# First version of a raw-Bass kernel: top-k mask search for the next batch overlapped with a routed FFN on the current one, five hand-synchronised engines

A Trainium2 kernel in raw Bass, reviewed for correctness before it was run.

## The reference

~~~python
import numpy as np
import jax
import jax.numpy as jnp
def _softmax(x, axis=-1):
    return jax.nn.softmax(x, axis=axis)
def _gelu(x):
    return jax.nn.gelu(x, approximate=True)
def _silu(x):
    return jax.nn.silu(x)
def _sigmoid(x):
    return jax.nn.sigmoid(x)
def _layernorm(x, axis=-1, eps=1e-05):
    m = jnp.mean(x, axis=axis, keepdims=True)
    v = jnp.var(x, axis=axis, keepdims=True)
    return (x - m) / jnp.sqrt(v + eps)
def _scatter_add(tgt, idx, src, axis=0):
    return tgt.at[idx].add(src)
def _segment_sum(src, seg, n):
    return jax.ops.segment_sum(src, seg, n)
kernel_name = 'mk_adaln_ffn_d1_seqx_r2_c25687'
def setup_inputs(seed: int=0):
    np.random.seed(seed)
    _w = jnp.asarray
    def _rec_inputs():
        import jax
        import jax.numpy as jnp
        _rk = jax.random.key(seed)
        x = 8.748e-05 + 1 * jax.random.normal(jax.random.fold_in(_rk, 1), (4, 1024, 1024), jnp.float32)
        _lenS = 1024 - jax.random.randint(jax.random.fold_in(_rk, 7), (4,), 0, max(1, 1024 // 4) + 1, jnp.int32)
        _lenS2 = 1024 - jax.random.randint(jax.random.fold_in(_rk, 8), (4,), 0, max(1, 1024 // 4) + 1, jnp.int32)
        fside_BxSx1_0 = -0.00499425 + 1.0058 * jax.random.normal(jax.random.fold_in(_rk, 11), (4, 1024, 1), jnp.float32)
        cond_2048 = 0.00513981 + 1.0024 * jax.random.normal(jax.random.fold_in(_rk, 12), (4, 1024), jnp.float32)
        return (x, fside_BxSx1_0, cond_2048)
    x, fside_BxSx1_0, cond_2048 = _rec_inputs()
    def _L0_cond_setup():
        import jax, jax.numpy as jnp
        import numpy as np
        G, N, K = (16, 1024, 10240)
        key = jax.random.key(seed)
        k1, k2, k3 = jax.random.split(key, 3)
        return {'emb_s': jax.random.normal(k1, (G, N, 1), dtype=jnp.float32), 'emb_t': jax.random.normal(k2, (G, 1, N), dtype=jnp.float32), 'attention_weights': jax.random.normal(k3, (G, N, N), dtype=jnp.float32), 'k': K}
    _L0_cond_all = _L0_cond_setup()
    _L0_cond_in = {k: v for k, v in _L0_cond_all.items() if k in ()}
    del _L0_cond_all
    def _L0_ffn_setup():
        import jax, jax.numpy as jnp
        import numpy as np
        B, S, H = (4, 1024, 1024)
        E = 8
        F = H // E
        TOPK = 2
        LORA_R = 16
        LORA_SCALE = 1.0
        key = jax.random.key(seed)
        ks = jax.random.split(key, 7)
        x = jax.random.normal(ks[0], (B, S, H), dtype=jnp.float32)
        G = jax.random.normal(ks[1], (H, E), dtype=jnp.float32)
        gate_w = jax.random.normal(ks[2], (E, F, H), dtype=jnp.float32) * np.float32(np.sqrt(2.0 / H))
        up_w = jax.random.normal(ks[3], (E, F, H), dtype=jnp.float32) * np.float32(np.sqrt(2.0 / H))
        down_w = jax.random.normal(ks[4], (E, H, F), dtype=jnp.float32) * np.float32(np.sqrt(2.0 / F))
        lora_A = jax.random.normal(ks[5], (E, LORA_R, H), dtype=jnp.float32) * np.float32(np.sqrt(2.0 / H))
        lora_B = jax.random.normal(ks[6], (E, H, LORA_R), dtype=jnp.float32) * np.float32(np.sqrt(2.0 / LORA_R))
        return {'x': x, 'G': G, 'gate_w': gate_w, 'up_w': up_w, 'down_w': down_w, 'lora_A': lora_A, 'lora_B': lora_B}
    _L0_ffn_all = _L0_ffn_setup()
    _L0_ffn_in = {k: v for k, v in _L0_ffn_all.items() if k in ('G', 'gate_w', 'up_w', 'down_w', 'lora_A', 'lora_B')}
    del _L0_ffn_all
    return {'x': x, 'fside_BxSx1_0': fside_BxSx1_0, 'cond_2048': cond_2048, 'L0_ffn_G': _L0_ffn_in['G'], 'L0_ffn_gate_w': _L0_ffn_in['gate_w'], 'L0_ffn_up_w': _L0_ffn_in['up_w'], 'L0_ffn_down_w': _L0_ffn_in['down_w'], 'L0_ffn_lora_A': _L0_ffn_in['lora_A'], 'L0_ffn_lora_B': _L0_ffn_in['lora_B']}
def reference(x, fside_BxSx1_0, cond_2048, L0_ffn_G, L0_ffn_gate_w, L0_ffn_up_w, L0_ffn_down_w, L0_ffn_lora_A, L0_ffn_lora_B):
    import jax
    import jax.numpy as jnp
    def _L0_cond_ref(emb_s, emb_t, attention_weights, k):
        import jax, jax.numpy as jnp
        import numpy as np
        G, N, K = (16, 1024, 10240)
        g, n = (emb_s.shape[0], emb_s.shape[1])
        adj = emb_s * emb_t
        att = jax.nn.softmax(attention_weights, axis=-1) * (1.0 / np.sqrt(n).astype(np.float32))
        adj = adj * att
        diag = jnp.arange(n)
        adj = adj.at[:, diag, diag].set(-jnp.inf)
        flat = adj.reshape(g, n * n)
        _, idx = jax.lax.top_k(flat, k)
        rows = jnp.arange(g)[:, None]
        out = jnp.zeros((g, n * n), dtype=adj.dtype).at[rows, idx].set(1.0)
        return out.reshape(g, n, n)
    def _L0_ffn_ref(x, G, gate_w, up_w, down_w, lora_A, lora_B):
        import jax, jax.numpy as jnp
        import numpy as np
        B, S, H = (4, 1024, 1024)
        E = 8
        F = H // E
        TOPK = 2
        LORA_R = 16
        LORA_SCALE = 1.0
        scores = jax.nn.softmax(jnp.einsum('bsh,he->bse', x, G), axis=-1)
        value, indices = jax.lax.top_k(scores, TOPK)
        onehot = jax.nn.one_hot(indices, E, dtype=value.dtype)
        w = jnp.einsum('bsk,bske->bse', value, onehot)
        gate = jax.nn.silu(jnp.einsum('bsh,efh->bsef', x, gate_w))
        up = jnp.einsum('bsh,efh->bsef', x, up_w)
        gated = gate * up
        out = jnp.einsum('bsef,bse,ehf->bsh', gated, w, down_w)
        lr = jnp.einsum('bsh,erh->bser', x, lora_A)
        out = out + LORA_SCALE * jnp.einsum('bser,bse,ehr->bsh', lr, w, lora_B)
        return out
    x = x + _L0_ffn_ref(_L0_cond_ref(fside_BxSx1_0, cond_2048[:, None, :], x, 10240), L0_ffn_G, L0_ffn_gate_w, L0_ffn_up_w, L0_ffn_down_w, L0_ffn_lora_A, L0_ffn_lora_B)
    return x
_drawn_inputs = setup_inputs
def setup_inputs(seed=0):
    import zlib
    import numpy as np
    out = dict(_drawn_inputs(seed))
    spreads = {}
    factors = {'L0_ffn_gate_w': 2.778, 'L0_ffn_up_w': 2.766, 'L0_ffn_down_w': 2.764}
    for name, (base, spread) in spreads.items():
        noise = np.random.default_rng([zlib.crc32(name.encode()), seed]).standard_normal(out[name].shape)
        drawn = base * np.exp(spread * noise) if base else spread * noise
        out[name] = jnp.asarray(drawn.astype(out[name].dtype))
    for name, factor in factors.items():
        out[name] = (out[name] * factor).astype(out[name].dtype)
    return out
~~~

## The kernel

A first version; none has passed the check yet.

The kernel builds a 0/1 mask per batch by searching for the threshold that keeps 10240 scaled softmax entries, then runs a top-2 routed FFN plus a LoRA term on that mask and adds the residual. The gate, up and LoRA A weights are split once into fp16 high and low parts, transposed on the tensor engine and kept in SBUF. While the FFN of batch b runs, the vector and scalar engines count entries for batch b+1 between FFN slots, and LoRA is treated as a ninth slot beside the eight experts. Ordering between the engines is by explicit semaphores with closed-form counts, in the FFN per batch, half and slot.

~~~python
from contextlib import ExitStack
import concourse.bass as bass
from concourse import mybir
ALU = mybir.AluOpType
ACT = mybir.ActivationFunctionType
AX = mybir.AxisListType
F32 = mybir.dt.float32
F16 = mybir.dt.float16
BF16 = mybir.dt.bfloat16
I32 = mybir.dt.int32
U32 = mybir.dt.uint32
P = 128
K_TOP = 10240
SEARCH_STEPS = 10
DVE_COLS = 3072
GUESS = 7.17
SLOPE = 1.3 / 1.92
FLT_TINY = 2.0 ** -100
W_LIFT = 2.0 ** 14
TO_POWER = 2.0 ** 23 + 1.0
ROUTE_LIFT = 2.0 ** 12
def build(nc, x, side, cond, G, gate_w, up_w, down_w, lora_A, lora_B, out):
    B, S, H = x.shape
    E, F, _ = gate_w.shape
    R = lora_A.shape[1]
    C = S // P
    HT = H // P
    NJ = 2 * E + 1
    LORA = 2 * E
    NK = E + 1
    HALVES = 2
    TOK = S // HALVES
    CH = C // HALVES
    SLOTS = HALVES * NK
    N2 = H // TOK
    OUTS = C * N2
    PARTS = 3
    NV = C * S
    ACT_COLS = NV - DVE_COLS
    STEPS = SEARCH_STEPS
    ALONE = 5
    SUMS = STEPS + 2
    assert F == P and E * R == P and E == 8 and TOK == 512 and C == 8 and N2 == 2
    SLOT_SCALE = {1: (0, 1), 2: (2, 3), 3: (4, 5), 4: (6, 7)}
    SLOT_STEP = {5: 1, 6: 2, 7: 3, 8: 4}
    BANK_STEP = {0: 5, 1: 6, 2: 7, 3: 8, 4: 9, 5: 10}
    MASK_BANK, CHECK_BANK = 6, 7
    with ExitStack() as ctx:
        def sb(name, shape, dt):
            return ctx.enter_context(nc.sbuf_tensor(name, shape, dt))
        def ps(name, shape, dt=F32):
            return ctx.enter_context(nc.psum_tensor(name, shape, dt))
        def sem(name):
            return ctx.enter_context(nc.semaphore(name))
        w1_hi = sb("w1_hi", [P, HT, NJ, P], F16)
        w1_lo = sb("w1_lo", [P, HT, NJ, P], F16)
        g_parts = sb("g_parts", [P, HT, PARTS, E], BF16)
        wd = sb("wd", [P, NK, H], F32)
        maskT = sb("maskT", [P, HT, S], F16)
        mask = sb("mask", [P, NV], F16)
        v = sb("v", [P, C, S], F32)
        gated = sb("gated", [P, NK, TOK], F32)
        t_row = sb("t_row", [P, S], F32)
        stage = sb("stage", [P, 2, H], F32)
        act_out = sb("act_out", [P, 2, TOK], F32)
        ones = sb("ones", [P, P], F32)
        neg_half = sb("neg_half", [P, P], F32)
        ident = sb("ident", [P, P], F16)
        pick = sb("pick", [PARTS * E, NK, P], F16)
        wT = sb("wT", [PARTS * E, TOK], F16)
        w_parts = sb("w_parts", [P, C, PARTS, E], F16)
        small = sb("small", [P, 112], F32)
        v_flat = v[:, :, :].rearrange("p c s -> p (c s)")
        w_stage = maskT[:, :, :].rearrange("p a b -> p (a b)").bitcast(F32).rearrange(
            "p (n k) -> p n k", n=4)
        gated_flat = gated[:, :, :].rearrange("p a b -> p (a b)").bitcast(F16)
        half_hi = [gated_flat[:, i * H:(i + 1) * H] for i in range(2)]
        half_lo = [gated_flat[:, (2 + i) * H:(3 + i) * H] for i in range(2)]
        stage_flat = stage[:, :, :].rearrange("p a b -> p (a b)")
        ident32 = stage_flat[:, 0:P]
        g_raw = stage_flat[:, P:P + HT * E].rearrange("p (a e) -> p a e", a=HT)
        g_rest = stage_flat[:, 2 * P:2 * P + HT * E].rearrange("p (a e) -> p a e", a=HT)
        rt = act_out[:, :, :].rearrange("p a b -> p (a b)")
        def rt_part(i, dt=F32):
            return rt[:, i * C * E:(i + 1) * C * E].bitcast(dt).rearrange("p (c e) -> p c e", c=C)
        logits, top8, prob, onehot, rest = (rt_part(i) for i in (0, 1, 3, 4, 5))
        top_at = rt_part(2, U32)
        cells = [0]
        def cell(n=1):
            cells[0] += n
            assert cells[0] <= 112
            return small[:, cells[0] - n:cells[0]]
        descale = cell(NJ + 1)
        expert_no = cell(E)
        neg_max, row_sum, coef, side_t = cell(C), cell(C), cell(C), cell(C)
        z_route = cell(C)
        dve_cnt, act_cnt = cell(), cell()
        lo_pair, hi_pair, now_pair = cell(2), cell(2), cell(2)
        miss_pos, miss_neg = cell(2), cell(2)
        gap, width, t_sum, miss_all = cell(), cell(), cell(), cell()
        w_sum, w_c, w_d, w_scale = cell(2), cell(2), cell(2), cell(2)
        bit, code, cand, flip, keep = cell(), cell(), cell(), cell(), cell()
        part_cnt, all_cnt, eq_cnt, quota, carry, gt_all = (cell() for _ in range(6))
        neg_ones = cell()
        pg = ps("pg", [P, 2, TOK])
        pu = ps("pu", [P, 2, TOK])
        po = ps("po", [P, N2, TOK])
        pwb = ps("pwb", [P, TOK])
        pm = ps("pm", [P, TOK])
        scores = pm[:, 0:C * PARTS * E].rearrange("p (c k e) -> p c e k", c=C, k=PARTS)
        total = pm[:, 200:201]
        wT_ps = pm[0:PARTS * E, TOK // 2:TOK].bitcast(F16)
        turn_ps = pm[:, :].bitcast(F16).rearrange("p (t k) -> p t k", t=HT)
        w_banks = [b.bitcast(F16).rearrange("p (t k) -> p t k", t=HT)
                   for b in (pg[:, 0, :], pg[:, 1, :], pu[:, 0, :], pu[:, 1, :])]
        down_bank = po[:, :, :].rearrange("p a b -> p (a b)").rearrange("p (t k) -> p t k", t=HT)
        x_landed = [sem(f"x_landed{c}") for c in range(C)]
        t_landed, side_landed, g_landed = sem("t_landed"), sem("side_landed"), sem("g_landed")
        w_landed = [sem(f"w_landed{i}") for i in range(3)]
        consts_ready = sem("consts_ready")
        w_summed, w_scaled, hi_cut, w_cut = (sem(n) for n in ("w_summed", "w_scaled", "hi_cut", "w_cut"))
        w_turned, down_turned, w_stored = sem("w_turned"), sem("down_turned"), sem("w_stored")
        g_cut = sem("g_cut")
        max_ready, exp_done, v_scaled, diag_done = (
            sem(n) for n in ("max_ready", "exp_done", "v_scaled", "diag_done"))
        threshold_ready, dve_counted, act_counted, summed = (
            sem(n) for n in ("threshold_ready", "dve_counted", "act_counted", "summed"))
        mask_ready, mask_turned, maskT_ready = (sem(n) for n in ("mask_ready", "mask_turned", "maskT_ready"))
        scores_ready, logits_ready, probs_ready, route_ready, route_turned, route_stored = (
            sem(n) for n in ("scores_ready", "logits_ready", "probs_ready", "route_ready",
                             "route_turned", "route_stored"))
        gate_up_done, act_done, route_spread, gated_ready = (
            sem(n) for n in ("gate_up_done", "act_done", "route_spread", "gated_ready"))
        down_done, out_added = sem("down_done"), sem("out_added")
        residual_landed = [sem(f"residual_landed{i}") for i in range(2)]
        out_stored = [sem(f"out_stored{i}") for i in range(2)]
        x_rows = x.rearrange("b (p c) h -> b p c h", c=C)
        out_rows = out.rearrange("b (p c) h -> b p c h", c=C)
        side_rows = side.rearrange("b (p c) o -> b p (c o)", c=C)
        down_rows = down_w.rearrange("e (t p) f -> e p t f", p=P)
        lora_B_rows = lora_B.rearrange("e (t p) r -> p t e r", p=P)
        lora_A_rows = lora_A.rearrange("e r h -> (e r) h")
        def load_batch(q, n):
            q.dma_start(side_t, side_rows[n]).then_inc(side_landed, 16)
            q.dma_start(t_row[:, :], cond_rows(n)).then_inc(t_landed, 16)
            for c in range(C):
                q.dma_start(v[:, c, :], x_rows[n][:, c, :]).then_inc(x_landed[c], 16)
        def cond_rows(n):
            return cond[n].partition_broadcast(P)
        def act_counts(n, k):
            first = STEPS - ALONE
            if isinstance(n, int) and n == 0:
                return k - ALONE
            return first + STEPS * (n - 1) + k
        block = ctx.enter_context(nc.Block())
        @block.sync
        def _(sp):
            load_batch(sp, 0)
            sp.dma_start(g_raw, G.rearrange("(t p) e -> p t e", p=P)).then_inc(g_landed, 16)
            def load_weights(e, lora):
                sp.wait_ge(w_cut, 2 * e)
                if lora:
                    sp.dma_start(w_stage[:, 0, :], lora_A_rows).then_inc(w_landed[0], 16)
                else:
                    sp.dma_start(w_stage[:, 0, :], gate_w[e]).then_inc(w_landed[0], 16)
                    sp.dma_start(w_stage[:, 1, :], up_w[e]).then_inc(w_landed[1], 16)
                sp.wait_ge(down_turned, e)
                tile = w_stage[:, 2, :]
                if lora:
                    for t in range(HT):
                        sp.dma_start(tile[:, t * P:(t + 1) * P].rearrange("p (e r) -> p e r", e=E),
                                     lora_B_rows[:, t]).then_inc(w_landed[2], 16)
                else:
                    sp.dma_start(tile.rearrange("p (t f) -> p t f", t=HT),
                                 down_rows[e]).then_inc(w_landed[2], 16)
            with sp.Fori(0, E) as e:
                load_weights(e, False)
            load_weights(E, True)
            sp.wait_ge(down_turned, NK)
            sp.wait_ge(g_cut, 1)
            def body(b):
                def load_residual(i):
                    sp.dma_start(stage[:, i % 2, :], x_rows[b][:, i, :]).then_inc(
                        residual_landed[i % 2], 16)
                for i in range(2):
                    sp.wait_ge(out_stored[i], 64 * b)
                    load_residual(i)
                for i in range(C):
                    sp.wait_ge(out_added, OUTS * b + N2 * (i + 1))
                    sp.dma_start(out_rows[b][:, i, :], stage[:, i % 2, :]).then_inc(
                        out_stored[i % 2], 16)
                    if i + 2 < C:
                        sp.wait_ge(out_stored[i % 2], 64 * b + 16 * (i // 2 + 1))
                        load_residual(i + 2)
            with sp.Fori(0, B) as b:
                body(b)
            for i in range(2):
                sp.wait_ge(out_stored[i], 64 * B)
        @block.gpsimd
        def _(pool):
            nc.gpsimd.memset(ones[:, :], 1.0)
            nc.gpsimd.memset(neg_half[:, :], -0.5)
            nc.gpsimd.memset(ident[:, :], 0.0)
            nc.gpsimd.memset(neg_ones, -1.0)
            nc.gpsimd.memset(ident32, 0.0)
            nc.gpsimd.memset(pick[:, :, :], 0.0)
            nc.gpsimd.iota(expert_no.bitcast(I32), pattern=[[1, E]], base=0, channel_multiplier=0)
            pool.drain()
            for eye in (ident[:, :], ident32):
                nc.gpsimd.affine_select(out=eye, in_=eye, compare_op=ALU.not_equal, fill=1.0, base=0,
                                        pattern=[[-1, P]], channel_multiplier=1)
            for part in range(PARTS):
                eng = pick[:, 0:E, :]
                nc.gpsimd.affine_select(out=eng, in_=eng, compare_op=ALU.not_equal,
                                        fill=1.0 / ROUTE_LIFT, base=-part * E,
                                        pattern=[[-1, E], [0, P]], channel_multiplier=1)
                eng = pick[:, E, :].rearrange("p (e r) -> p e r", e=E)
                nc.gpsimd.affine_select(out=eng, in_=eng, compare_op=ALU.not_equal,
                                        fill=1.0 / ROUTE_LIFT, base=-part * E,
                                        pattern=[[-1, E], [0, R]], channel_multiplier=1)
                pool.drain()
            nc.gpsimd.tensor_copy(expert_no, expert_no.bitcast(I32))
            pool.drain()
            pool.sem_inc(consts_ready, 1)
            pool.wait_ge(g_landed, 16)
            rest_of = g_raw
            for part in range(PARTS):
                nc.gpsimd.tensor_copy(g_parts[:, :, part, :], rest_of)
                pool.drain()
                if part < PARTS - 1:
                    nc.gpsimd.tensor_tensor(g_rest, rest_of, g_parts[:, :, part, :], ALU.subtract)
                    pool.drain()
                    rest_of = g_rest
            pool.sem_inc(g_cut, 1)
            def diagonal(n):
                for c in range(C):
                    pool.wait_ge(v_scaled, C * n + c + 1)
                    nc.gpsimd.affine_select(out=v[:, c, :], in_=v[:, c, :], compare_op=ALU.not_equal,
                                            fill=float("-inf"), base=c, pattern=[[-1, S]],
                                            channel_multiplier=C).then_inc(diag_done, 1)
            def one_bit(a, c_, d_):
                nc.gpsimd.tensor_scalar(c_, a, TO_POWER, 1.0, ALU.mult, ALU.mult)
                pool.drain()
                nc.gpsimd.tensor_tensor(d_, c_, a, ALU.subtract)
                pool.drain()
                nc.gpsimd.tensor_tensor(a, c_, d_, ALU.subtract)
                pool.drain()
            def cut(e, i):
                s, c_, d_, sc = (a[:, i:i + 1] for a in (w_sum, w_c, w_d, w_scale))
                pool.wait_ge(w_summed, 2 * e + i + 1)
                nc.gpsimd.tensor_scalar(s, s, FLT_TINY, 1.0 / W_LIFT, ALU.max, ALU.mult)
                pool.drain()
                one_bit(s, c_, d_)
                nc.gpsimd.tensor_tensor(sc, s, neg_ones, ALU.pow)
                pool.drain()
                one_bit(sc, c_, d_)
                nc.gpsimd.tensor_copy(descale[:, bass.ds(2 * e + i, 1)], s)
                pool.drain()
                pool.sem_inc(w_scaled, 1)
            def low(e, i):
                pool.wait_ge(hi_cut, 2 * e + i + 1)
                nc.gpsimd.tensor_scalar(w_stage[:, i, :], w_stage[:, i, :], w_scale[:, i:i + 1], 1.0,
                                        ALU.mult, ALU.mult)
                pool.drain()
                nc.gpsimd.tensor_tensor(half_lo[i], w_stage[:, i, :], half_hi[i],
                                        ALU.subtract).then_inc(w_cut, 1)
            def cut_weights(e, n_tiles):
                for i in range(n_tiles):
                    cut(e, i)
                for i in range(n_tiles):
                    if i == 0:
                        pool.wait_ge(w_turned, 4 * e)
                    low(e, i)
            with pool.Fori(0, E // 2) as e:
                cut_weights(e, 2)
            diagonal(0)
            with pool.Fori(E // 2, E) as e:
                cut_weights(e, 2)
            cut_weights(E, 1)
            with pool.Fori(1, B) as n:
                pool.wait_ge(mask_ready, n)
                load_batch(pool, n)
                diagonal(n)
        @block.tensor
        def _(pe):
            pe.wait_ge(consts_ready, 1)
            def sum_partitions(n, k, shared):
                pe.wait_ge(dve_counted, SUMS * n + k + 1)
                if shared:
                    pe.wait_ge(act_counted, act_counts(n, k))
                last = pe.matmul(total, ones[:, :], dve_cnt, start=True, stop=not shared)
                if shared:
                    last = pe.matmul(total, neg_half[:, :], act_cnt, start=False, stop=True)
                last.then_inc(summed, 1)
            def turn_weights(e, n_tiles):
                pe.wait_ge(w_stored, 5 * e)
                for i in range(n_tiles):
                    pe.wait_ge(hi_cut, 2 * e + i + 1)
                    for t in range(HT):
                        last = pe.transpose(w_banks[2 * i][:, t, :],
                                            half_hi[i][:, t * P:(t + 1) * P], ident[:, :])
                    last.then_inc(w_turned, 1)
                    pe.wait_ge(w_cut, 2 * e + i + 1)
                    for t in range(HT):
                        last = pe.transpose(w_banks[2 * i + 1][:, t, :],
                                            half_lo[i][:, t * P:(t + 1) * P], ident[:, :])
                    last.then_inc(w_turned, 1)
            def turn_down(e, landed):
                pe.wait_ge(w_landed[2], landed)
                for t in range(HT):
                    last = pe.transpose(down_bank[:, t, :], w_stage[:, 2, t * P:(t + 1) * P], ident32)
                last.then_inc(down_turned, 1)
            def turn_mask(n, c):
                pe.wait_ge(mask_ready, n + 1)
                pe.wait_ge(maskT_ready, C * n + c)
                for t in range(HT):
                    last = pe.transpose(turn_ps[:, t, :],
                                        mask[:, c * S + t * P:c * S + (t + 1) * P], ident[:, :])
                last.then_inc(mask_turned, 1)
            with pe.Fori(0, E // 2) as e:
                turn_weights(e, 2)
                turn_down(e, 16 * (e + 1))
            sum_partitions(0, 0, False)
            with pe.Fori(E // 2, E) as e:
                turn_weights(e, 2)
                turn_down(e, 16 * (e + 1))
                sum_partitions(0, e - (E // 2 - 1), False)
            turn_weights(E, 1)
            turn_down(E, 16 * (E + HT))
            sum_partitions(0, ALONE, False)
            for k in range(ALONE + 1, STEPS + 1):
                sum_partitions(0, k, True)
            sum_partitions(0, STEPS + 1, False)
            for c in range(C):
                turn_mask(0, c)
            pe.wait_ge(g_cut, 1)
            def body(b, more):
                pe.wait_ge(maskT_ready, C * (b + 1))
                for c in range(C):
                    for t in range(HT):
                        last = pe.matmul(pm[:, c * PARTS * E:(c + 1) * PARTS * E],
                                         maskT[:, t, c * P:(c + 1) * P],
                                         g_parts[:, t, :, :].rearrange("p k e -> p (k e)"),
                                         start=(t == 0), stop=(t == HT - 1))
                last.then_inc(scores_ready, 1)
                if more:
                    sum_partitions(b + 1, 0, False)
                def first_layer(tile, bank, half):
                    for t in range(HT):
                        for w in (w1_hi, w1_lo):
                            last = pe.matmul(bank, w[:, t, tile, :],
                                             maskT[:, t, half * TOK:(half + 1) * TOK],
                                             start=(t == 0 and w is w1_hi),
                                             stop=(t == HT - 1 and w is w1_lo))
                    return last
                def spread_route(half, k):
                    pe.wait_ge(route_stored, HALVES * b + half + 1)
                    pe.wait_ge(gated_ready, SLOTS * b + NK * half + k)
                    pe.matmul(pwb[:, :], pick[:, k, :], wT[:, :], start=True,
                              stop=True).then_inc(route_spread, 1)
                for half in range(HALVES):
                    for s in range(NK):
                        slot = NK * half + s
                        pe.wait_ge(gated_ready, SLOTS * b + max(slot - 1, 0))
                        last = first_layer(2 * s, pg[:, slot % 2, :], half)
                        if s >= 1:
                            spread_route(half, s - 1)
                        if more and half == 0 and s - 1 in SLOT_STEP:
                            sum_partitions(b + 1, SLOT_STEP[s - 1], True)
                        if s < E:
                            last = first_layer(2 * s + 1, pu[:, slot % 2, :], half)
                        else:
                            pass
                        if s < E:
                            last.then_inc(gate_up_done, 1)
                        if s == 0:
                            pe.wait_ge(route_ready, b + 1)
                            for c in range(CH):
                                last = pe.transpose(
                                    wT_ps[:, c * P:(c + 1) * P],
                                    w_parts[:, half * CH + c, :, :].rearrange("p k e -> p (k e)"),
                                    ident[:, :])
                            last.then_inc(route_turned, 1)
                    spread_route(half, E)
                    for c in range(CH):
                        for n in range(N2):
                            bank = CH * N2 * half + N2 * c + n
                            pe.wait_ge(out_added, OUTS * b + max(bank - 1, 0))
                            for k in range(NK):
                                if c == 0 and n == 0 and k in (0, NK - 2, NK - 1):
                                    pe.wait_ge(gated_ready, SLOTS * b + NK * half + max(k + 1, NK - 2))
                                last = pe.matmul(po[:, n, :], gated[:, k, c * P:(c + 1) * P],
                                                 wd[:, k, n * TOK:(n + 1) * TOK],
                                                 start=(k == 0), stop=(k == NK - 1))
                            last.then_inc(down_done, 1)
                            if not more:
                                continue
                            if half == 0:
                                k_at = bank - 1
                                if k_at == -1:
                                    sum_partitions(b + 1, max(SLOT_STEP.values()), True)
                                elif k_at in BANK_STEP:
                                    sum_partitions(b + 1, BANK_STEP[k_at], True)
                                elif k_at == MASK_BANK:
                                    sum_partitions(b + 1, STEPS + 1, False)
                            else:
                                turn_mask(b + 1, bank - CH * N2)
            with pe.Fori(0, B - 1) as b:
                body(b, True)
            body(B - 1, False)
        @block.scalar
        def _(act):
            def exponentials(n):
                for c in range(C):
                    act.wait_ge(max_ready, 2 * n + c // CH + 1)
                    nc.scalar.activation(v[:, c, :], v[:, c, :], ACT.Exp, bias=neg_max[:, c:c + 1],
                                         accum_out=row_sum[:, c:c + 1]).then_inc(exp_done, 1)
            def count(n, k):
                act.wait_ge(diag_done, C * (n + 1))
                act.wait_ge(threshold_ready, act_threshold(n, k))
                nc.scalar.activation(mask[:, DVE_COLS:NV], v_flat[:, DVE_COLS:NV], ACT.Sign,
                                     bias=now_pair[:, 0:1], scale=-1.0,
                                     accum_out=act_cnt).then_inc(act_counted, 1)
            def act_threshold(n, k):
                return STEPS * n + k
            def store_mask(n, c):
                act.wait_ge(mask_turned, C * n + c + 1)
                nc.scalar.copy(maskT[:, :, c * P:(c + 1) * P], turn_ps).then_inc(maskT_ready, 1)
            def cut_high(e, n_tiles):
                for i in range(n_tiles):
                    act.wait_ge(w_landed[i], 16 * (e + 1))
                    if i == 0:
                        act.wait_ge(w_turned, 4 * e)
                    nc.scalar.activation(half_hi[i], w_stage[:, i, :], ACT.Abs,
                                         accum_out=w_sum[:, i:i + 1]).then_inc(w_summed, 1)
                for i in range(n_tiles):
                    act.wait_ge(w_scaled, 2 * e + i + 1)
                    nc.scalar.activation(half_hi[i], w_stage[:, i, :], ACT.Copy,
                                         scale=w_scale[:, i:i + 1]).then_inc(hi_cut, 1)
            def store_weights(e, n_tiles):
                for i in range(n_tiles):
                    for j, w in enumerate((w1_hi, w1_lo)):
                        act.wait_ge(w_turned, 4 * e + 2 * i + j + 1)
                        nc.scalar.copy(w[:, :, bass.ds(2 * e + i, 1), :].rearrange("p t o k -> p t (o k)"),
                                       w_banks[2 * i + j]).then_inc(w_stored, 1)
                act.wait_ge(down_turned, e + 1)
                nc.scalar.copy(wd[:, bass.ds(e, 1), :].rearrange("p o h -> p (o h)"),
                               po[:, :, :].rearrange("p a b -> p (a b)")).then_inc(w_stored, 1)
            with act.Fori(0, E // 4) as e:
                cut_high(e, 2)
                store_weights(e, 2)
            exponentials(0)
            with act.Fori(E // 4, E) as e:
                cut_high(e, 2)
                store_weights(e, 2)
            cut_high(E, 1)
            store_weights(E, 1)
            for k in range(ALONE + 1, STEPS + 1):
                count(0, k)
            for c in range(C):
                store_mask(0, c)
            def body(b, more):
                if more:
                    exponentials(b + 1)
                act.wait_ge(logits_ready, b + 1)
                nc.scalar.activation(prob, logits, ACT.Exp).then_inc(probs_ready, 1)
                for half in range(HALVES):
                    for s in range(NK):
                        slot = NK * half + s
                        if slot == 0:
                            act.wait_ge(route_ready, b + 1)
                        act.wait_ge(gate_up_done, SLOTS * b + slot + 1)
                        act.wait_ge(gated_ready, SLOTS * b + max(slot - 1, 0))
                        nc.scalar.activation(act_out[:, slot % 2, :], pg[:, slot % 2, :],
                                             ACT.Silu if s < E else ACT.Copy,
                                             scale=descale[:, 2 * s:2 * s + 1]).then_inc(act_done, 1)
                        if s == 0:
                            act.wait_ge(route_turned, HALVES * b + half + 1)
                            nc.scalar.copy(wT[:, :], wT_ps).then_inc(route_stored, 1)
                        if more and half == 0 and s in SLOT_STEP:
                            count(b + 1, SLOT_STEP[s])
                    if more and half == 0:
                        for bank in BANK_STEP:
                            count(b + 1, BANK_STEP[bank])
                    if more and half == 1:
                        for c in range(C):
                            store_mask(b + 1, c)
            with act.Fori(0, B - 1) as b:
                body(b, True)
            body(B - 1, False)
        @block.vector
        def _(dve):
            V = nc.vector
            V.memset(bit, 0.0)
            dve.wait_ge(consts_ready, 1)
            def maxima(n):
                for c in range(C):
                    dve.wait_ge(x_landed[c], 16 * (n + 1))
                    last = V.tensor_reduce(neg_max[:, c:c + 1], v[:, c, :], AX.X, ALU.max, negate=True)
                    if c % CH == CH - 1:
                        last.then_inc(max_ready, 1)
            def side_sum(n):
                dve.wait_ge(side_landed, 16 * (n + 1))
                dve.wait_ge(t_landed, 16 * (n + 1))
                V.tensor_reduce(t_sum, t_row[:, :], AX.X, ALU.add, apply_absolute_value=True)
                V.tensor_reduce(dve_cnt, side_t, AX.X, ALU.add,
                                apply_absolute_value=True).then_inc(dve_counted, 1)
            def coefficients(n):
                dve.wait_ge(exp_done, C * (n + 1))
                V.reciprocal(coef, row_sum)
                dve.drain()
                V.scalar_tensor_tensor(coef, coef, 1.0 / float(S) ** 0.5, side_t, ALU.mult, ALU.mult)
                dve.drain()
            def scale(n, c):
                V.scalar_tensor_tensor(v[:, c, :], v[:, c, :], coef[:, c:c + 1], t_row[:, :],
                                       ALU.mult, ALU.mult).then_inc(v_scaled, 1)
            def first_threshold(n):
                dve.wait_ge(summed, SUMS * n + 1)
                now = now_pair[:, 0:1]
                V.scalar_tensor_tensor(now, total, GUESS / (float(S) ** 3.5), t_sum,
                                       ALU.mult, ALU.mult)
                V.memset(lo_pair[:, 0:1], 0.0)
                V.memset(lo_pair[:, 1:2], 3.0 * K_TOP)
                V.memset(hi_pair[:, 1:2], -float(K_TOP))
                dve.drain()
                V.tensor_scalar(hi_pair[:, 0:1], now, 8.0, None, ALU.mult)
            def next_threshold(n, k, shared):
                dve.wait_ge(summed, SUMS * n + k + 1)
                now, miss = now_pair[:, 0:1], now_pair[:, 1:2]
                V.tensor_scalar(miss, total, (P * ACT_COLS / 2 if shared else 0) - float(K_TOP), None,
                                ALU.add)
                dve.drain()
                for flag, op in ((miss_pos, ALU.is_ge), (miss_neg, ALU.is_lt)):
                    V.tensor_scalar(flag.bitcast(I32), miss.to_broadcast([P, 2]), 0.0, None, op)
                dve.drain()
                V.copy_predicated(lo_pair, miss_pos.bitcast(I32), now_pair)
                V.copy_predicated(hi_pair, miss_neg.bitcast(I32), now_pair)
                dve.drain()
                if k == 1:
                    V.tensor_scalar(gap, miss, SLOPE / K_TOP, -0.4, ALU.mult, ALU.max)
                    V.tensor_scalar(width, miss_pos[:, 0:1].bitcast(I32), 0.002, -0.001,
                                    ALU.mult, ALU.add)
                    dve.drain()
                    V.scalar_tensor_tensor(gap, gap, 1.0, width, ALU.min, ALU.add)
                    dve.drain()
                    V.scalar_tensor_tensor(now, gap, now, now, ALU.mult, ALU.add)
                else:
                    V.tensor_tensor(gap, lo_pair[:, 1:2], hi_pair[:, 1:2], ALU.subtract)
                    V.tensor_tensor(width, hi_pair[:, 0:1], lo_pair[:, 0:1], ALU.subtract)
                    dve.drain()
                    V.reciprocal(gap, gap)
                    dve.drain()
                    V.tensor_tensor(gap, gap, lo_pair[:, 1:2], ALU.mult)
                    dve.drain()
                    V.scalar_tensor_tensor(now, gap, width, lo_pair[:, 0:1], ALU.mult, ALU.add)
            def step(n, k, shared, before_shared):
                if k == 1:
                    first_threshold(n)
                else:
                    next_threshold(n, k - 1, before_shared)
                dve.drain()
                dve.sem_inc(threshold_ready, 1)
                if k == 1:
                    dve.wait_ge(diag_done, C * (n + 1))
                cols = DVE_COLS if shared else NV
                V.tensor_scalar(mask[:, 0:cols], v_flat[:, 0:cols], now_pair[:, 0:1], None,
                                ALU.is_ge, ALU.add, accum_out=dve_cnt).then_inc(dve_counted, 1)
            def make_mask(n):
                next_threshold(n, STEPS, True)
                dve.drain()
                V.tensor_scalar(mask[:, :], v_flat, lo_pair[:, 0:1], None,
                                ALU.is_ge, ALU.add, accum_out=dve_cnt).then_inc(dve_counted, 1)
            def spread(cnt, table):
                for q in range(4):
                    V.tensor_copy(table[0:32, P + 32 * q:P + 32 * (q + 1)],
                                  cnt[32 * q:32 * (q + 1), :].to_broadcast([32, 32]))
                dve.drain()
                V.transpose(table[0:32, 0:P], table[0:32, P:2 * P])
                dve.drain()
                for q in range(1, 4):
                    V.tensor_copy(table[32 * q:32 * (q + 1), 0:P], table[0:32, 0:P])
                dve.drain()
            def general_mask(n):
                table = t_row
                as_int = lambda a: a.bitcast(I32)
                V.memset(as_int(bit), -2 ** 31)
                V.memset(as_int(code), 0)
                dve.drain()
                with dve.Fori(0, 32):
                    V.tensor_tensor(as_int(cand), as_int(code), as_int(bit), ALU.bitwise_or)
                    dve.drain()
                    V.tensor_scalar(as_int(flip), as_int(cand), 31, -1, ALU.arith_shift_right,
                                    ALU.bitwise_xor)
                    dve.drain()
                    V.tensor_scalar(as_int(flip), as_int(flip), -2 ** 31, None, ALU.bitwise_or)
                    dve.drain()
                    V.tensor_tensor(as_int(cand), as_int(cand), as_int(flip), ALU.bitwise_xor)
                    dve.drain()
                    V.tensor_scalar(mask[:, :], v_flat, cand, None, ALU.is_ge, ALU.add,
                                    accum_out=part_cnt)
                    dve.drain()
                    spread(part_cnt, table)
                    V.tensor_reduce(all_cnt, table[:, 0:P], AX.X, ALU.add)
                    dve.drain()
                    V.tensor_scalar(as_int(keep), all_cnt, float(K_TOP), -1.0, ALU.is_ge, ALU.mult)
                    dve.drain()
                    V.tensor_tensor(as_int(keep), as_int(keep), as_int(bit), ALU.bitwise_and)
                    dve.drain()
                    V.tensor_tensor(as_int(code), as_int(code), as_int(keep), ALU.bitwise_or)
                    V.tensor_scalar(bit.bitcast(U32), bit.bitcast(U32), 1, None,
                                    ALU.logical_shift_right)
                    dve.drain()
                V.tensor_scalar(as_int(flip), as_int(code), 31, -1, ALU.arith_shift_right,
                                ALU.bitwise_xor)
                dve.drain()
                V.tensor_scalar(as_int(flip), as_int(flip), -2 ** 31, None, ALU.bitwise_or)
                dve.drain()
                V.tensor_tensor(as_int(cand), as_int(code), as_int(flip), ALU.bitwise_xor)
                dve.drain()
                V.tensor_scalar(mask[:, :], v_flat, cand, None, ALU.is_gt, ALU.add, accum_out=part_cnt)
                dve.drain()
                spread(part_cnt, table)
                V.tensor_reduce(gt_all, table[:, 0:P], AX.X, ALU.add)
                V.tensor_scalar(mask[:, :], v_flat, cand, None, ALU.is_equal, ALU.add,
                                accum_out=eq_cnt)
                dve.drain()
                spread(eq_cnt, table)
                V.tensor_tensor_scan(table[:, P:2 * P], table[:, 0:P], table[:, 0:P], 0.0,
                                     ALU.add, ALU.max)
                dve.drain()
                V.tensor_tensor(table[:, 0:P], table[:, P:2 * P], ident[:, :], ALU.mult)
                dve.drain()
                V.tensor_reduce(quota, table[:, 0:P], AX.X, ALU.add)
                dve.drain()
                V.tensor_tensor(quota, eq_cnt, quota, ALU.subtract)
                dve.drain()
                V.tensor_tensor(quota, quota, gt_all, ALU.subtract)
                dve.drain()
                V.tensor_scalar(quota, quota, float(K_TOP), None, ALU.add)
                V.memset(carry, 0.0)
                dve.drain()
                for c in range(C):
                    tie = mask[:, c * S:(c + 1) * S]
                    V.tensor_tensor_scan(table[:, :], tie, tie, carry, ALU.add, ALU.max)
                    dve.drain()
                    V.tensor_copy(carry, table[:, S - 1:S])
                    V.scalar_tensor_tensor(tie, table[:, :], quota, tie, ALU.is_le, ALU.mult)
                    dve.drain()
                    V.scalar_tensor_tensor(tie, v[:, c, :], cand, tie, ALU.is_gt, ALU.add)
                    dve.drain()
            def check_mask(n):
                dve.wait_ge(summed, SUMS * n + STEPS + 2)
                V.tensor_scalar(miss_all, total, -float(K_TOP), None, ALU.add)
                dve.drain()
                missed = dve.value_load(miss_all[0:1, :].bitcast(I32))
                with dve.If(missed != 0):
                    general_mask(n)
                dve.drain()
                dve.sem_inc(mask_ready, 1)
            maxima(0)
            side_sum(0)
            coefficients(0)
            for c in range(C):
                scale(0, c)
            for k in range(1, STEPS + 1):
                step(0, k, k > ALONE, k - 1 > ALONE)
            make_mask(0)
            check_mask(0)
            def route(b):
                dve.wait_ge(scores_ready, b + 1)
                V.tensor_reduce(logits, scores, AX.X, ALU.add)
                dve.drain()
                for c in range(C):
                    V.max(top8[:, c, :], logits[:, c, :])
                dve.drain()
                for c in range(C):
                    V.max_index(top_at[:, c, :], top8[:, c, :], logits[:, c, :])
                dve.drain()
                V.tensor_tensor(logits, logits, top8[:, :, 0:1].to_broadcast([P, C, E]),
                                ALU.subtract).then_inc(logits_ready, 1)
                number = expert_no.unsqueeze(1).to_broadcast([P, C, E])
                V.tensor_tensor(onehot, number, top_at[:, :, 0:1].to_broadcast([P, C, E]), ALU.is_equal)
                V.tensor_tensor(rest, number, top_at[:, :, 1:2].to_broadcast([P, C, E]), ALU.is_equal)
                dve.drain()
                V.tensor_tensor(onehot, onehot, rest, ALU.add)
                dve.wait_ge(probs_ready, b + 1)
                V.tensor_reduce(z_route, prob, AX.X, ALU.add)
                dve.drain()
                V.reciprocal(z_route, z_route)
                V.scalar_tensor_tensor(rest, prob, ROUTE_LIFT, onehot, ALU.mult, ALU.mult)
                dve.drain()
                V.tensor_tensor(rest, rest, z_route.unsqueeze(2).to_broadcast([P, C, E]), ALU.mult)
                dve.drain()
                for part in range(PARTS):
                    last = V.tensor_copy(w_parts[:, :, part, :], rest)
                    if part < PARTS - 1:
                        dve.drain()
                        V.tensor_tensor(rest, rest, w_parts[:, :, part, :], ALU.subtract)
                        dve.drain()
                last.then_inc(route_ready, 1)
            def gate(b, half, s):
                slot = NK * half + s
                h_act = act_out[:, slot % 2, :]
                dve.wait_ge(act_done, SLOTS * b + slot + 1)
                if s < E:
                    V.scalar_tensor_tensor(h_act, pu[:, slot % 2, :], descale[:, 2 * s + 1:2 * s + 2],
                                           h_act, ALU.mult, ALU.mult)
                    dve.drain()
                dve.wait_ge(route_spread, SLOTS * b + slot + 1)
                V.tensor_tensor(gated[:, s, :], h_act, pwb[:, :], ALU.mult).then_inc(gated_ready, 1)
            def add_output(b, bank):
                tile, n = bank // N2, bank % N2
                dve.wait_ge(down_done, OUTS * b + bank + 1)
                if n == 0:
                    dve.wait_ge(residual_landed[tile % 2], 64 * b + 16 * (tile // 2 + 1))
                part = stage[:, tile % 2, n * TOK:(n + 1) * TOK]
                V.tensor_tensor(part, po[:, n, :], part, ALU.add).then_inc(out_added, 1)
            def body(b, more):
                if more:
                    maxima(b + 1)
                    side_sum(b + 1)
                route(b)
                for half in range(HALVES):
                    for s in range(NK):
                        if more and half == 0:
                            if s == min(SLOT_SCALE):
                                coefficients(b + 1)
                            for c in SLOT_SCALE.get(s, ()):
                                scale(b + 1, c)
                        if s >= 1:
                            gate(b, half, s - 1)
                        if more and half == 0 and s in SLOT_STEP:
                            step(b + 1, SLOT_STEP[s], True, True)
                    gate(b, half, E)
                    for j in range(CH * N2):
                        if more and half == 0:
                            if j in BANK_STEP:
                                step(b + 1, BANK_STEP[j], True, True)
                            if j == MASK_BANK:
                                make_mask(b + 1)
                            if j == CHECK_BANK:
                                add_output(b, j)
                                check_mask(b + 1)
                                continue
                        add_output(b, CH * N2 * half + j)
            with dve.Fori(0, B - 1) as b:
                body(b, True)
            body(B - 1, False)
_INS = ['x', 'fside_BxSx1_0', 'cond_2048', 'L0_ffn_G', 'L0_ffn_gate_w', 'L0_ffn_up_w',
        'L0_ffn_down_w', 'L0_ffn_lora_A', 'L0_ffn_lora_B']
_OUTS = [((4, 1024, 1024), 'float32')]
def kernel(**inputs):
    import numpy as _np
    import concourse.bacc as _bacc
    from concourse import mybir as _mybir
    from concourse.bass_utils import run_bass_kernel_spmd as _run
    nc = _bacc.Bacc("TRN2", target_bir_lowering=False, num_devices=1)
    arrays, args = {}, []
    for name in _INS:
        a = _np.ascontiguousarray(inputs[name])
        arrays[f"in_{name}_dram"] = a
        args.append(nc.dram_tensor(f"in_{name}_dram", a.shape, _mybir.dt.from_np(a.dtype),
                                   kind="ExternalInput").ap())
    for i, (shape, dtype) in enumerate(_OUTS):
        dt = _mybir.dt.from_np(_np.dtype(dtype))
        args.append(nc.dram_tensor(f"out_{i}_dram", shape, dt, kind="ExternalOutput").ap())
    build(nc, *args)
    r = _run(nc, [arrays], core_ids=[0])
    return r.results[0]["out_0_dram"]
~~~

## The check

The check is the build for the chip, then a run in the instruction-level simulator with its race detector on. The run must end, and the outputs must be finite and agree with the reference within bounds. The ways it can end:

A. it passes
B. a data race: two accesses to the same memory (SBUF, PSUM or DRAM) that nothing orders, a PSUM bank conflict among them
C. a semaphore race: a wait that different increments can meet, or an increment or clear that is not ordered with a wait and can change what the wait sees
D. deadlock or hang: instructions wait on each other for ever, whether the build finds the cycle, the simulator stops, or the run times out
E. NaN or inf turns up in an output or on the way
F. wrong values: finite, but they differ from the reference by more than the check allows
G. a read of memory that was never written or still holds another tile's data, or an access out of bounds
H. the build refuses the kernel: no space, an operand or instruction that the hardware rules do not allow, or a check of the builder such as low-precision accumulation
I. the chip stops the program with an error

## The review, before the run

**Space.** The SBUF tensors sum to 212672 bytes per partition, against about 208 KiB usable (224 KiB less the 16 KiB DMA scratch). PSUM is exactly 8 banks. `small` uses 102 of 112 cells. Tight, but it fits.

**Weight phase.**
- `w_stage` is reloaded after `w_cut >= 2*e` and `down_turned >= e`.
- `half_hi` and `half_lo` are rewritten after `w_turned >= 4*e`.
- Banks are rewritten after `w_stored >= 5*e`, which is four halves plus one down copy.
- The last `w_landed[2]` wait is 16*(8+8) = 256, matching eight loads plus eight LoRA pieces.
- `stage` is handed over from `ident32` and `g_raw` after `down_turned >= 9` and `g_cut >= 1`. Safe.

**Search.**
- `dve_counted` and `summed` each rise 12 times per batch: side sum, ten steps, mask.
- `act_counts` gives k-5 for batch 0 and 5+10(n-1)+k after it, matching the ACT counts.
- `dve_cnt`, `act_cnt` and `now_pair` are rewritten only after the matching `summed`. Safe.
- `mask`, `v` and `t_row` are handed over through `mask_ready`. Safe.

**Layout and numerics.**
- The token order 8p+c agrees in `x_rows`, the diagonal select, `maskT` and `out_rows`.
- The power-of-two rounding with `TO_POWER` works at the edges of a binade.
- The three-part split of G and the routing weights keeps about fp32 precision.
- The diagonal is filled with -inf, but it only meets comparisons and Sign.
- The scores matmul mixes an fp16 and a bf16 operand, a small build risk.

**Bank `pm`.** It holds `scores`, `total`, `wT_ps` and `turn_ps`.
- Right after `scores_ready`, PE runs `sum_partitions(b + 1, 0, False)`, which waits only for `side_sum(b + 1)`. DVE issued that before `route(b)`.
- So PE can write column 200 while DVE reads columns 0 to 191 of the same bank. The bytes differ. The Trainium skill (PSUM page) says such a pair collides on the chip whatever the columns.
- In half 1, the `wT_ps` transposes are likewise not ordered after the `total` read in `check_mask`.
- This is a real doubt if the detector works by bank.

**FFN slots, the place that deserves the least trust.** There are `SLOTS = 18` slots per batch: nine per half, the ninth being LoRA (s = 8 = E). ACT waits in every slot on

`act.wait_ge(gate_up_done, SLOTS * b + slot + 1)`

PE signals under

`if s < E: last.then_inc(gate_up_done, 1)`

For s = 8, `last` is the LoRA product in `pg`, and nothing increments `gate_up_done`. That is 8 increments per half and 16 per batch, against waits that assume 9 and 18.

Trace of b = 0, half 0:
- Slots 0 to 7 run, leaving `gate_up_done` = 8, `act_done` = 8 and `gated_ready` = 8.
- At slot 8, PE issues the LoRA product, spreads route 7 and runs a count sum. `spread_route(0, 8)` needs `gated_ready >= 8`, so it passes.
- ACT at slot 8 waits for `gate_up_done >= 9`.
- DVE finishes `step(1, 4)`, enters `gate(b, 0, E)` and waits for `act_done >= 9`, which ACT has not given.
- PE starts the down projection. At c = 0, n = 0, k = 8 it waits for `gated_ready >= max(9, 7) = 9`, which DVE has not given.
- PE's ninth `gate_up_done` increment is at slot 9 in half 1, behind that wait.

ACT waits on PE, PE on DVE and DVE on ACT. SP waits for `out_added >= 2` and Pool for `mask_ready >= 2`; neither can break the cycle. No other line increments `gate_up_done`.

**Other slot waits.** `pg` and `pu` are rewritten after `gated_ready >= 18b + slot - 1`, which covers the reads of slot-2. `po` waits on `out_added`, and `stage` on `out_stored` and `out_added`. These are sound.

The earlier bank sharing in `pm` could be reported before the stall, which is the main alternative.

Chances: A 2%, B 8%, C 1%, D 83%, E 1%, F 1%, G 1%, H 3%, I 0%.

Forecast: D

## The result

The version produced NaN or inf.

~~~text
NonfiniteError: v has 1024 nonfinite elements, 0.09765625%
~~~

## The repair

A later version passed the same check. Against the failing version:

~~~diff
--- before.py
+++ after.py
@@ -16,6 +16,7 @@
 GUESS = 7.17
 SLOPE = 1.3 / 1.92
 FLT_TINY = 2.0 ** -100
+LOWEST = -3.4028234663852886e38
 W_LIFT = 2.0 ** 14
 TO_POWER = 2.0 ** 23 + 1.0
 ROUTE_LIFT = 2.0 ** 12
@@ -155,7 +156,6 @@
         block = ctx.enter_context(nc.Block())
         @block.sync
         def _(sp):
-            load_batch(sp, 0)
             sp.dma_start(g_raw, G.rearrange("(t p) e -> p t e", p=P)).then_inc(g_landed, 16)
             def load_weights(e, lora):
                 sp.wait_ge(w_cut, 2 * e)
@@ -198,6 +198,7 @@
                 sp.wait_ge(out_stored[i], 64 * B)
         @block.gpsimd
         def _(pool):
+            load_batch(pool, 0)
             nc.gpsimd.memset(ones[:, :], 1.0)
             nc.gpsimd.memset(neg_half[:, :], -0.5)
             nc.gpsimd.memset(ident[:, :], 0.0)
@@ -236,7 +237,7 @@
                 for c in range(C):
                     pool.wait_ge(v_scaled, C * n + c + 1)
                     nc.gpsimd.affine_select(out=v[:, c, :], in_=v[:, c, :], compare_op=ALU.not_equal,
-                                            fill=float("-inf"), base=c, pattern=[[-1, S]],
+                                            fill=LOWEST, base=c, pattern=[[-1, S]],
                                             channel_multiplier=C).then_inc(diag_done, 1)
             def one_bit(a, c_, d_):
                 nc.gpsimd.tensor_scalar(c_, a, TO_POWER, 1.0, ALU.mult, ALU.mult)
@@ -247,6 +248,7 @@
                 pool.drain()
             def cut(e, i):
                 s, c_, d_, sc = (a[:, i:i + 1] for a in (w_sum, w_c, w_d, w_scale))
+                pool.wait_ge(consts_ready, 1)
                 pool.wait_ge(w_summed, 2 * e + i + 1)
                 nc.gpsimd.tensor_scalar(s, s, FLT_TINY, 1.0 / W_LIFT, ALU.max, ALU.mult)
                 pool.drain()
@@ -258,6 +260,7 @@
                 pool.drain()
                 pool.sem_inc(w_scaled, 1)
             def low(e, i):
+                pool.wait_ge(consts_ready, 1)
                 pool.wait_ge(hi_cut, 2 * e + i + 1)
                 nc.gpsimd.tensor_scalar(w_stage[:, i, :], w_stage[:, i, :], w_scale[:, i:i + 1], 1.0,
                                         ALU.mult, ALU.mult)
@@ -278,6 +281,7 @@
                 cut_weights(e, 2)
             cut_weights(E, 1)
             with pool.Fori(1, B) as n:
+                pool.wait_ge(consts_ready, 1)
                 pool.wait_ge(mask_ready, n)
                 load_batch(pool, n)
                 diagonal(n)
@@ -336,6 +340,8 @@
             pe.wait_ge(g_cut, 1)
             def body(b, more):
                 pe.wait_ge(maskT_ready, C * (b + 1))
+                if more:
+                    sum_partitions(b + 1, 0, False)
                 for c in range(C):
                     for t in range(HT):
                         last = pe.matmul(pm[:, c * PARTS * E:(c + 1) * PARTS * E],
@@ -343,8 +349,6 @@
                                          g_parts[:, t, :, :].rearrange("p k e -> p (k e)"),
                                          start=(t == 0), stop=(t == HT - 1))
                 last.then_inc(scores_ready, 1)
-                if more:
-                    sum_partitions(b + 1, 0, False)
                 def first_layer(tile, bank, half):
                     for t in range(HT):
                         for w in (w1_hi, w1_lo):
@@ -363,18 +367,18 @@
                         slot = NK * half + s
                         pe.wait_ge(gated_ready, SLOTS * b + max(slot - 1, 0))
                         last = first_layer(2 * s, pg[:, slot % 2, :], half)
+                        if s == E:
+                            last.then_inc(gate_up_done, 1)
                         if s >= 1:
                             spread_route(half, s - 1)
                         if more and half == 0 and s - 1 in SLOT_STEP:
                             sum_partitions(b + 1, SLOT_STEP[s - 1], True)
                         if s < E:
-                            last = first_layer(2 * s + 1, pu[:, slot % 2, :], half)
-                        else:
-                            pass
-                        if s < E:
-                            last.then_inc(gate_up_done, 1)
+                            first_layer(2 * s + 1, pu[:, slot % 2, :], half).then_inc(gate_up_done, 1)
                         if s == 0:
                             pe.wait_ge(route_ready, b + 1)
+                            if more and half == 1:
+                                pe.wait_ge(mask_ready, b + 2)
                             for c in range(CH):
                                 last = pe.transpose(
                                     wT_ps[:, c * P:(c + 1) * P],
@@ -502,9 +506,9 @@
             def side_sum(n):
                 dve.wait_ge(side_landed, 16 * (n + 1))
                 dve.wait_ge(t_landed, 16 * (n + 1))
-                V.tensor_reduce(t_sum, t_row[:, :], AX.X, ALU.add, apply_absolute_value=True)
                 V.tensor_reduce(dve_cnt, side_t, AX.X, ALU.add,
                                 apply_absolute_value=True).then_inc(dve_counted, 1)
+                V.tensor_reduce(t_sum, t_row[:, :], AX.X, ALU.add, apply_absolute_value=True)
             def coefficients(n):
                 dve.wait_ge(exp_done, C * (n + 1))
                 V.reciprocal(coef, row_sum)
@@ -717,8 +721,8 @@
                 V.tensor_tensor(part, po[:, n, :], part, ALU.add).then_inc(out_added, 1)
             def body(b, more):
                 if more:
+                    side_sum(b + 1)
                     maxima(b + 1)
-                    side_sum(b + 1)
                 route(b)
                 for half in range(HALVES):
                     for s in range(NK):
~~~

## Which parts matter

Each of these was run through the same check:

- the repair without its part at lines 250 to 261 (from `pool.wait_ge(w_summed, 2 * e + i + 1)`) of the failing version: passed the check
- only the part of the repair at lines 19 to 158 (from `W_LIFT = 2.0 ** 14`) of the failing version: deadlocked ("DeadlockException: Deadlock detected! / simulate(): machine quiescent with 59 timeline(s) still parked — deadlock: /   core 0 I-245: parked on SemWait { wait: SyncWait { sync_type: semaphore, id: 115, ant_name: Some("w_summed"), wait_mode: sem_ge_reg, wait_value: None, wait_reg: Some("Pool_tmp_242") }, receive_overhead_ns: 35 }")
- the repair without its part at lines 201 to 239 (from `nc.gpsimd.memset(ones[:, :], 1.0)`) of the failing version: deadlocked ("DeadlockException: Deadlock detected! / simulate(): machine quiescent with 59 timeline(s) still parked — deadlock: /   core 0 I-246: parked on SemWait { wait: SyncWait { sync_type: semaphore, id: 115, ant_name: Some("w_summed"), wait_mode: sem_ge_reg, wait_value: None, wait_reg: Some("Pool_tmp_243") }, receive_overhead_ns: 35 }")
- the repair without its part at lines 281 to 339 (from `pool.wait_ge(mask_ready, n)`) of the failing version: deadlocked ("DeadlockException: Deadlock detected! / simulate(): machine quiescent with 11 timeline(s) still parked — deadlock: /   core 0 I-108: parked on SemWait { wait: SyncWait { sync_type: semaphore, id: 145, ant_name: Some("out_added"), wait_mode: sem_ge_reg, wait_value: None, wait_reg: Some("SP_tmp_105") }, receive_overhead_ns: 0 }")
- the repair without its part at lines 346 to 366 (from `if more:`) of the failing version: failed with a data race ("PsumBankConflict: PSUM bank conflict (core 0): DVE READ(pm) and the earlier PE WRITE(pm) both use PSUM bank 7, partitions 0-31, and nothing orders them: the earlier instruction is PE instruction #491 and engine DVE is only synchronized with PE instructions through #490. Two engines may not access one 2048-byte PSUM bank within the same 32-partition quadrant at the same time, reads included and whether or not their bytes overlap (here partitions 0-127 on PE and 0-127 on DVE): the bank is one single-ported RAM per partition and the hardware does not arbitr")
- the repair without its part at lines 371 to 721 (from `last = first_layer(2 * s + 1, pu[:, slot % 2, :], half)`) of the failing version: failed with a data race ("PsumBankConflict: PSUM bank conflict (core 0): PE WRITE(pm) and the earlier DVE READ(pm) both use PSUM bank 7, partitions 0-31, and nothing orders them: the earlier instruction is DVE instruction #328 and engine PE is only synchronized with DVE instructions through #325. Two engines may not access one 2048-byte PSUM bank within the same 32-partition quadrant at the same time, reads included and whether or not their bytes overlap (here partitions 0-127 on DVE and 0-23 on PE): the bank is one single-ported RAM per partition and the hardware does not arbitr")

## Why

**Fault.** `diagonal` writes infinities on purpose: `fill=float("-inf"), base=c, pattern=[[-1, S]],` with `channel_multiplier=C`. The select replaces the element where 8p + c - s is zero, so each chunk gets one infinity per partition, 128 in all. Eight chunks give 1024. `v` holds 128 * 8 * 1024 = 1048576 elements, and 1024 / 1048576 = 0.09765625%. Both numbers in the message match one batch's complete diagonal.

**Order of events for batch 0.**
- ACT takes exponentials, DVE scales each chunk and raises `v_scaled`, and Pool fills that chunk and raises `diag_done`.
- DVE's `step(0, 1, ...)` waits for `diag_done` = 8. Because `shared` is false at k = 1, it then compares all of `v_flat` with the threshold.
- That is the first instruction in code order whose operand holds all 1024 infinities. A check on the first fill alone would have counted 128.

The message does not name the instruction, so this placement is an inference. It lies before the FFN body of batch 0.

**What removes it.** `fill=LOWEST`, with the constant `LOWEST = -3.4028234663852886e38`, makes the diagonal finite. The mask should not change, because the diagonal still lies below every threshold that keeps 10240 of the other entries. On ACT, `scale=-1.0` with the threshold as bias stays finite and positive. The reference itself sets the diagonal to -inf, so the edit satisfies the check; nothing shown says the infinities gave a wrong result.

**What the part runs say about it.** None isolates the fill.
- The part at lines 19 to 158 defines `LOWEST` and also deletes `load_batch(sp, 0)`.
- The part at lines 201 to 239 changes the fill and also adds `load_batch(pool, 0)`.
- Either run leaves batch 0 unloaded. DVE stops in `maxima(0)`, ACT stops in `exponentials(0)` after two weight trips, and Pool stops at its next `w_summed` wait. Those deadlocks come from splitting the move.

Why the load moved from SP to Pool is not settled.

**Other faults that lay behind this one.**
- *Scores against the next sum.* The repair without lines 346 to 366 keeps the old `sum_partitions(b + 1, 0, False)` after `scores_ready`. It fails on a DVE read of `pm` against PE instruction #491, with DVE synchronized only through #490. This fits DVE reading `scores` while PE writes `total`. Running that sum before the score matmuls removes it.
- *Supporting order on DVE.* `side_sum` now precedes `maxima`, and the `dve_cnt` reduction comes first inside it. That lets the earlier sum start sooner. No run tests these swaps alone.
- *Route transposes against `total`.* The repair without lines 371 to 721 fails on a PE write of partitions 0-23, the shape of `wT_ps`, after a DVE read of `pm`. This fits the half-1 transposes and `check_mask`. The new `pe.wait_ge(mask_ready, b + 2)` orders them.
- *LoRA slot.* The old code raised `gate_up_done` only for s < E, while ACT waited on it in all nine slots. The added `if s == E:` increment supplies the ninth. No run shows this stall by itself: of the two runs that lacked the increment, the one without lines 346 to 366 stopped on the bank conflict first, and the one with only lines 19 to 158 stopped on the missing load.

The deadlock without lines 281 to 339 is another split move. The early sum is missing while the late one has been deleted, so DVE's `first_threshold` for the next batch never gets its `summed`.

**Unneeded lines.** The `consts_ready` waits in `cut` and `low` are not required: the repair passed without lines 250 to 261.

The smallest repair of the reported failure is the finite fill alone (not run). By the other runs and the code, that version should then meet the `pm` conflict, unless something that the moved load cures shows first.

## On a chip

Nothing shown says the infinities would do harm on a chip: the reference uses -inf there too, and for DVE's comparisons the code needs only that it ranks below the threshold. The Trainium skill (ScalarE activation tables) says an infinite input takes a per-function special result, and the value for `Sign` is not shown, so the ACT counts with -inf are unproven. The `pm` bank conflicts behind this fault could do harm, since the skill's PSUM page reports a collision error and mostly wrong data for the reader when two engines meet in one bank and quadrant at the same time.

## The review in hindsight

The review saw the line and passed it: "The diagonal is filled with -inf, but it only meets comparisons and Sign." It asked whether the infinity would spoil the arithmetic. It assumed without checking that a harmless infinity is also an accepted one, although the check requires finite values on the way as well. Following `v` from `diagonal` to the first `step` would have shown a DVE operand with 1024 infinities, before any FFN slot runs.

The second slip is order. The missing `gate_up_done` increment was counted correctly, 16 against 18 per batch, and the repair adds exactly that increment. But it bites at slot 8 of the first FFN body, after the whole search for batch 0.

Both `pm` conflicts were named correctly, and the runs that left out their cures reported conflicts of that shape. The first of them also lies before slot 8 in code order, so the stall was not even the next failure. The review conceded this possibility in one sentence and still put 83% on the stall.

## What to carry to other kernels

Treat a deliberate infinity in a buffer as a failure when the check tests operands for finiteness, even if every consumer would handle it; a finite sentinel below all thresholds serves the same comparisons. When several faults are found, place each in execution order before deciding which shows first, since setup and first-batch code usually runs before the steady-state slots. Order PSUM accesses by bank and not by column: disjoint columns of one bank, on the same 32-partition quadrant, still need a semaphore between PE and DVE.
